# A change to a kernel

A Trainium2 kernel in raw Bass. Each change is traced through the code before it is run; then its result is given, and at the end why.

## The inputs

From the reference program:

~~~python
kernel_name = 'mk_hybrid_d1_jaxref_r8_27d63e'
~~~

The reference program's inputs, by name, type and shape:

~~~text
L0_attn_a_x: float32 [1, 2048, 128]
L0_attn_a_qkv_w: float32 [384, 128]
L0_attn_a_qkv_b: float32 [384]
L0_attn_a_proj_w: float32 [128, 128]
L0_attn_a_proj_b: float32 [128]
L0_attn_b_w_qkv: float32 [384, 128]
L0_attn_b_w_proj: float32 [128, 128]
L0_attn_b_b_proj: float32 [128]
L0_ffn_W_r: float32 [128, 128]
L0_ffn_W_k: float32 [128, 128]
L0_ffn_W_v: float32 [128, 128]
L0_ffn_mu_r: float32 [128]
L0_ffn_mu_k: float32 [128]
~~~

## The kernel

This version passes the check below. Parts that the changes do not touch are left out, as marked.

~~~python
from contextlib import ExitStack
import concourse.bass as bass
from concourse import mybir
ALU = mybir.AluOpType
ACT = mybir.ActivationFunctionType
AX = mybir.AxisListType
F32 = mybir.dt.float32
BF16 = mybir.dt.bfloat16
P = 128
N = 2048
C = 128
H = 16
D = C // H
NT = N // P
CHUNKS = 4
TPC = NT // CHUNKS
CW = N // CHUNKS
QUADS = 4
HQ = H // QUADS
UNITS = CHUNKS * QUADS
STEPS = NT
LN_EPS = 1e-5
Z_EPS = 2.0 ** -23
SCALE = float(D) ** -0.5
SL = 64
S_MAX = 32
S_C = 40
SCORE_BANKS = 3
PROBS = 12
LEAD = STEPS + 2
LAG = 2
SUMS_STEP = 2
STORE_SUMS_STEP = LAG - 1
ATT_STEP = 5
PROJ_STEP = 7
QUERY_STEPS = (9, 11)
STACK_STEPS = (14, 15)
LATE_PE = {-1: [("ht", 0)], 0: [("ht", 1)], 1: [("rk", 0)], 2: [("v", 0), ("ht", 2)], 3: [("rk", 1)], 4: [("v", 1)],
           5: [("ht3", 0)], 6: [("rk", 2)], 7: [("v", 2)], 9: [("qkv3", 0)], 11: [("ht3", 1)], 12: [("ht3", 2)]}
LATE_ACT = {-1: [("ht", 0)], 0: [("ht", 1)], 1: [("gate", 0)], 2: [("ht", 2)], 3: [("gate", 1)],
            5: [("ht3", 0)], 6: [("gate", 2)], 11: [("ht3", 1)], 12: [("ht3", 2)]}
LATE_DVE = {-3: [("stats", 4), ("apply", 4)], -2: [("stats", 5), ("apply", 5)],
            -1: [("constants", 0), ("mix", 0), ("stats", 6)], 0: [("mix", 1), ("apply", 6)], 1: [("square", 0)],
            2: [("add", 0), ("stats", 7)], 3: [("mix", 2), ("square", 1), ("apply", 7)], 4: [("add", 1), ("stats", 8)],
            6: [("square", 2), ("apply", 8)], 7: [("add", 2), ("stats", 9)], 9: [("apply", 9), ("qkv3", 0)]}
QKV3 = {i: "kvq" for i in range(CHUNKS)}
QKV3[CHUNKS - 2] = "kqv"
NORMS = [(0, i) for i in range(CHUNKS)] + [(which, i) for which in (1, 2) for i in range(CHUNKS - 1)]
NORMS += [(1, CHUNKS - 1), (2, CHUNKS - 1)] + [(3, i) for i in range(CHUNKS)]
ACT_NORMS = (0, 3)
POOL_K = 2
DVE_K = CHUNKS - POOL_K
B_PAIR = 0
B_RING = 4
B_OUT = 7
B_XT = 2
B_K, B_Q, B_V = 4, 5, 6
B_HT, B_R, B_KV, B_CTX = 0, 1, 2, 3
W_COLS = {}
for _name, _n in (("qkv", 3 * C), ("qkv_b", 3 * C), ("proj", C), ("proj_b", C), ("lin_qkv", 3 * C), ("lin_proj", C),
                  ("lin_proj_b", C), ("r", C), ("k", C), ("v", C), ("mu", 2)):
    W_COLS[_name] = (sum(n for _, n in W_COLS.values()), _n)
W_TOTAL = sum(n for _, n in W_COLS.values())
W_FIRST = 6 * C
K_COS, K_SIN, K_IDENT, K_BLOCK, K_TOTAL = 0, 64, 128, 256, 384
def beside(n, kt):
    if kt == SUMS_STEP and n > 0 and n % 2 == 0:
        return [("sums", n // 2 - 1)]
    if kt == ATT_STEP and n % QUADS == 0 and n > 0:
        return [("att", n)]
    if kt == PROJ_STEP and n % QUADS == 0 and n > 0:
        return [("proj", n)]
    if kt in QUERY_STEPS and n + 2 < UNITS:
        return [("queries", n + 2, QUERY_STEPS.index(kt))]
    if kt in STACK_STEPS and n + 1 < UNITS:
        return [("stack", n + 1, STACK_STEPS.index(kt))]
    return []
LAST_ITEM = ("att", UNITS)
def ring_places():
    keys = []
    for n in range(UNITS):
        for kt in range(STEPS):
            keys += [("scores", n, kt, h) for h in range(HQ)] + beside(n, kt)
    return keys + [LAST_ITEM]
def build(nc, x_in, w_in, k_in, out):
    ctx = ExitStack()
    with ctx:
        def sb(name, shape, dt):
            return ctx.enter_context(nc.sbuf_tensor(name, shape, dt))
        def sem(name):
            return ctx.enter_context(nc.semaphore(name))
        ps = ctx.enter_context(nc.psum_tensor("ps", [P, 8, 512], F32))
        w = sb("w", [P, W_TOTAL], F32)
        kc = sb("kc", [P, K_TOTAL], F32)
        identb = sb("identb", [P, P], BF16)
        x = sb("x", [P, NT, C], F32)
        stats = sb("stats", [P, TPC, 6], F32)
# ... lines 98 to 106 left out
        qa = sb("qa", [P, 2, HQ // 2, CW], BF16)
        qb = sb("qb", [P, 2, HQ // 2, CW], BF16)
# ... lines 109 to 114 left out
        first = first_raw[:, 0:(4 + CHUNKS + POOL_K) * 512].rearrange("p (a t c) -> p a t c", t=TPC, c=C)
# ... lines 116 to 118 left out
        qn_rows = qn_raw[:, :].bitcast(BF16).rearrange("p (t s) -> p t s", t=NT)
# ... lines 120 to 125 left out
        attT = first_raw[:, 3616:4128]
        turned = first_raw[:, 4128:4640]
        proj = first_raw[:, 4640:5152]
        def wcol(name, a=0, b=None):
            at, n = W_COLS[name]
            return w[:, at + a:at + (n if b is None else b)]
# ... lines 132 to 166 left out
        k_taken = sem("k_taken")
        qv_taken = sem("qv_taken")
        split_s = sem("k_split")
        dups_s = sem("k_repeated")
        q_split = sem("q_split")
        values_s = sem("values_ready")
        q0t_s = sem("first_queries_turned")
        q0_s = sem("first_queries_stored")
        xb_s = sem("x_with_proj_bias")
        kt_s = sem("keys_turned")
        kt_used = sem("keys_stored")
        chain = sem("dve_chain")
        late_chain = sem("dve_late_chain")
        pair_s = sem("pair_ready")
        pair_used = sem("pair_used")
        max_s = sem("max_ready")
        ring_s = sem("ring_ready")
        ring_used = sem("ring_used")
        pv_s = sem("sums_step_done")
        ot_s = sem("sums_stored")
# ... lines 187 to 200 left out
        ln_s = sem("lin_out_scaled")
        lt_s = sem("lin_out_turned")
        lta_s = sem("lin_out_stored")
        lp_s = sem("lin_proj_ready")
        lx_s = sem("lin_added")
        out_s = sem("out_written")
        block = ctx.enter_context(nc.Block())
        start_keys = [("keys", g, i) for g in range(1, QUADS) for i in range(CHUNKS - 1)]
        EARLY = len(start_keys)
        start_keys += [("keys", 1, CHUNKS - 1)] + [("queries", 1, a) for a in range(2)]
        start_keys += [("keys", g, CHUNKS - 1) for g in range(2, QUADS)] + [("stack", 0, a) for a in range(2)]
        RING0 = len(start_keys)
        place = {key: i for i, key in enumerate(start_keys + ring_places())}
        def ring(key, plus=1):
            return place[key] + plus
        def bank(key):
            return B_RING + place[key] % SCORE_BANKS
        @block.sync
        def _(sp):
            xv = x_in.rearrange("(t p) c -> p t c", p=P)
            ov = out.rearrange("(t p) c -> p t c", p=P)
            sp.dma_start(x[:, 0:TPC, :], xv[:, 0:TPC, :]).then_inc(x_in_s[0], 16)
            sp.dma_start(kc[:, :], k_in).then_inc(k_s, 16)
            sp.dma_start(w[:, 0:W_FIRST], w_in[:, 0:W_FIRST]).then_inc(w1_s, 16)
            for i in range(1, CHUNKS):
                sp.dma_start(x[:, i * TPC:(i + 1) * TPC, :], xv[:, i * TPC:(i + 1) * TPC, :]).then_inc(x_in_s[i], 16)
            sp.dma_start(w[:, W_FIRST:], w_in[:, W_FIRST:]).then_inc(w2_s, 16)
            for i in range(CHUNKS):
                sp.wait_ge(xf_s, CHUNKS + i + 1)
                sp.dma_start(ov[:, i * TPC:(i + 1) * TPC, :], x[:, i * TPC:(i + 1) * TPC, :]).then_inc(out_s, 16)
            sp.wait_ge(out_s, 16 * CHUNKS)
        @block.gpsimd
        def _(pool):
            links = [0]
            def link(ins):
                links[0] += 1
                ins.then_inc(pool_chain, 1)
                pool.wait_ge(pool_chain, links[0])
            def pads(raw):
                words = raw[:, :].rearrange("p (g s) -> p g s", s=SL // 2)
                pool.memset(words[:, :, S_MAX // 2:S_C // 2], 0.0)
                return pool.memset(words[:, :, (S_C + 16) // 2:], 0.0)
            def root(q):
                pool.wait_ge(stats_s, q + 1)
# ... lines 245 to 278 left out
            def split(z, to_, first_slots, second_slots, third_slot):
                z = z.rearrange("p t (h d) -> p t h d", h=H)
                for slots in (first_slots, second_slots):
                    for at in slots:
                        ins = pool.tensor_copy(to_[:, :, :, at:at + D], z)
                    link(ins)
                    part = to_[:, :, :, slots[0]:slots[0] + D]
                    if slots is first_slots:
                        link(pool.tensor_tensor(z, z, part, ALU.subtract))
                return pool.tensor_tensor(to_[:, :, :, third_slot:third_slot + D], z, part, ALU.subtract)
            def stack_q(i):
                pool.wait_ge(qv_taken, 2 * i + 1)
                link(rotate(qraw[:, i], i, 0))
                split(qraw[:, i], qn[:, i * TPC:(i + 1) * TPC], (0, 8, S_C), (16, 24), S_C + 8).then_inc(q_split, 1)
            def stack_k(i):
                pool.wait_ge(k_taken, i + 1)
                if i > DVE_K:
                    pool.wait_ge(split_s, i)
                z = kraw_pool[:, i - DVE_K]
                link(rotate(z, i, 1))
                pool.wait_ge(split_s, i)
                split(z, kn[:, i * TPC:(i + 1) * TPC], (0,), (8,), S_C).then_inc(split_s, 1)
# ... lines 301 to 318 left out
            for i in range(1, CHUNKS):
                pool.wait_ge(q_split, i)
                if i == 1:
                    pool.wait_ge(split_s, CHUNKS)
# ... lines 323 to 335 left out
        def _(act):
            def store_ht(q, dst, bank=B_OUT):
                act.wait_ge(xt_s, q + 1)
                act.activation(dst, ps[:, bank, :], ACT.Copy).then_inc(ht_s, 1)
            def apply_norm(q):
                i = NORMS[q][1]
                act.wait_ge(rstd_s, q + 1)
                if q >= 2:
                    act.wait_ge(xt_s, q - 1)
                for t in range(TPC):
                    ins = act.activation(xn[:, q % 2, t, :], x[:, i * TPC + t, :], ACT.Identity,
                                         bias=shift[:, q % CHUNKS, t:t + 1], scale=rstd[:, q % CHUNKS, t:t + 1])
                ins.then_inc(xn_s, 1)
            def store_k(i):
                act.wait_ge(k_mm, i + 1)
                act.activation(kraw_pool[:, i - DVE_K], ps[:, B_K, :].rearrange("p (t c) -> p t c", t=TPC),
                               ACT.Copy).then_inc(k_taken, 1)
            def store_qv(i):
                act.wait_ge(qv_mm, 2 * i + 1)
                act.activation(qraw[:, i], ps[:, B_Q, :].rearrange("p (t c) -> p t c", t=TPC),
                               ACT.Copy).then_inc(qv_taken, 1)
                act.wait_ge(qv_mm, 2 * i + 2)
                to = vt[:, i * TPC:(i + 1) * TPC, :, :].rearrange("p t (a b h) s -> p (t a) b h s", a=2, b=2)
                of = ps[:, B_V, :].rearrange("p (t b h d) -> p t b h d", b=2, h=HQ, d=D)
                for b in range(2):
                    ins = act.activation(to[:, :, b, :, 16 * b:16 * b + D], of[:, :, b], ACT.Copy)
                ins.then_inc(qv_taken, 1)
            def repeats(i):
                act.wait_ge(split_s, i + 1)
                t = slice(i * TPC, (i + 1) * TPC)
                k = kn[:, t, :, :]
                for to, of in ((16, 0), (24, 8), (S_C + 8, 0)):
                    last = act.activation(k[:, :, :, to:to + D], k[:, :, :, of:of + D], ACT.Copy)
                last.then_inc(dups_s, 1)
            def keys_of(bank, g, i):
                src = ps[:, bank, :].bitcast(BF16).rearrange("p (a n) -> p a n", a=2)
                return act.activation(kb[:, 2 * g:2 * g + 2, i * CW:(i + 1) * CW], src, ACT.Copy)
            def first_keys(i):
                act.wait_ge(kt_s, i + 1)
                keys_of(B_OUT, 0, i).then_inc(kt_used, 1)
            def first_queries():
                act.wait_ge(q0t_s, 1)
                src = ps[:, B_PAIR, :].bitcast(BF16).rearrange("p (a n) -> p a n", a=2)
                act.activation(qa[:, 0, :, :], src, ACT.Copy).then_inc(q0_s, 1)
            def first_ht(i):
                store_ht(i, ht0[:, 1 + i * CW:1 + (i + 1) * CW], B_XT + i % 2)
            apply_norm(0)
            apply_norm(1)
# ... lines 384 to 394 left out
            act.wait_ge(k_taken, DVE_K)
            store_k(2)
            store_qv(2)
            repeats(1)
            first_keys(1)
            store_k(3)
            store_qv(3)
            repeats(2)
            first_keys(2)
            def store_queries(n, a):
                act.wait_ge(ring_s, ring(("queries", n, a)))
                src = ps[:, bank(("queries", n, a)), 0:CW // 2].bitcast(BF16)
                act.activation(qa[:, n % 2, a, :], src, ACT.Copy).then_inc(ring_used, 1)
            def store_stack(n, a):
                act.wait_ge(ring_s, ring(("stack", n, a)))
                src = ps[:, bank(("stack", n, a)), 0:CW // 2].bitcast(BF16)
                act.activation(qb[:, n % 2, a, :], src, ACT.Copy).then_inc(ring_used, 1)
            def store_beside(key):
                what, n = key[:2]
                if what == "queries":
                    store_queries(n, key[2])
                elif what == "stack":
                    store_stack(n, key[2])
                else:
                    act.wait_ge(ring_s, ring(key))
                    of = ps[:, bank(key), :]
                    if what == "sums":
                        if n == 0:
                            act.wait_ge(q_split, CHUNKS)
                        ins = act.activation(turned, of, ACT.Copy)
                    elif what == "att":
                        ins = act.activation(attT, of, ACT.Copy)
                    else:
                        ins = act.activation(proj, of, ACT.Copy)
                    ins.then_inc(ring_used, 1)
            def store_sums(m):
                act.wait_ge(pv_s, (2 * m + 2) * STEPS)
                act.activation(ot[:, m % 2, :], ps[:, B_OUT, :], ACT.Copy).then_inc(ot_s, 1)
            def step(n, kt):
                g = n * STEPS + kt
                for h in range(HQ):
                    key = ("scores", n, kt, h)
                    act.wait_ge(ring_s, ring(key))
                    j = g * HQ + h
                    if h == 0 and g >= PROBS // HQ:
                        act.wait_ge(pv_s, g - PROBS // HQ + 1)
                    act.activation(probs[:, j % PROBS, :], ps[:, bank(key), :], ACT.Exp,
                                   scale=SCALE).then_inc(ring_used, 1)
                    if h == 1 and kt == STORE_SUMS_STEP and n >= 1 and n % 2 == 0:
                        store_sums(n // 2 - 1)
                for key in beside(n, kt):
                    store_beside(key)
                if n >= UNITS - 2:
                    for job, i in LATE_ACT.get((n - UNITS + 1) * STEPS + kt, ()):
                        if job == "gate":
                            gate_r(i)
                        else:
                            late_ht(1 if job == "ht" else 2, i)
            def late_ht(norm, i):
                dst = ht0 if norm == 2 else ht1
                store_ht(NORMS.index((norm, i)), dst[:, 1 + i * CW:1 + (i + 1) * CW], B_OUT if norm == 3 else B_HT)
            def gate_r(i):
                act.wait_ge(r_s, i + 1)
                if i >= 2:
                    act.wait_ge(xf_s, i - 1)
                act.activation(sg[:, i % 2, :], ps[:, B_R, :], ACT.Tanh, scale=0.5).then_inc(sg_s, 1)
            for key in start_keys:
                if key == start_keys[EARLY]:
                    repeats(CHUNKS - 1)
                    first_keys(CHUNKS - 1)
                if key[0] == "keys":
                    act.wait_ge(ring_s, ring(key))
                    keys_of(bank(key), *key[1:]).then_inc(ring_used, 1)
                elif key[0] == "queries":
                    store_queries(*key[1:])
                else:
                    store_stack(*key[1:])
            for n in range(UNITS):
                for kt in range(STEPS):
                    step(n, kt)
            store_sums(UNITS // 2 - 1)
            store_beside(LAST_ITEM)
            late_ht(1, CHUNKS - 1)
            gate_r(CHUNKS - 1)
            late_ht(2, CHUNKS - 1)
            def ffn(i):
# ... lines 481 to 491 left out
            def store_att3(i):
                act.wait_ge(lt_s, i + 1)
                act.activation(att3[:, i % 2, :], ps[:, 4 + i % 2, :], ACT.Copy).then_inc(lta_s, 1)
            def last_norm(i):
                apply_norm(NORMS.index((3, i)))
# ... lines 497 to 513 left out
        def _(pe):
            pe.wait_ge(k_s, 16)
            pe.wait_ge(identb_s, 1)
            def turn_xn(q, bank=B_OUT, free=None):
                pe.wait_ge(xn_s, q + 1)
                free = q if free is None else free
                if free > 0:
                    pe.wait_ge(ht_s, free)
                for t in range(TPC):
                    last = pe.transpose(ps[:, bank, t * P:(t + 1) * P], xn[:, q % 2, t, :], ident)
                last.then_inc(xt_s, 1)
            def qkv(i, part):
# ... lines 526 to 531 left out
                if i >= 1:
                    pe.wait_ge(free, i if part == 0 else 2 * i - 2 + part)
                for t in range(TPC):
                    tile = i * TPC + t
                    last = pe.matmul(ps[:, bank, t * C:(t + 1) * C], ht0[:, 1 + tile * P:1 + (tile + 1) * P],
                                     wcol("qkv", m * C, (m + 1) * C), start=True, stop=True)
                last.then_inc(ready, 1)
            def turn_keys(bank, g, i):
                dst = ps[:, bank, :].bitcast(BF16)
                for a in range(2):
                    for t in range(TPC):
                        src = kn_rows[:, i * TPC + t, 2 * SL * (2 * g + a):2 * SL * (2 * g + a + 1)]
                        at = a * CW + t * P
                        last = pe.transpose(dst[:, at:at + P], src, identb[:, :])
                return last
            def first_keys(i):
                pe.wait_ge(dups_s, i + 1)
                if i == 0:
                    pe.wait_ge(pads_s, 1)
                else:
                    pe.wait_ge(kt_used, i)
                turn_keys(B_OUT, 0, i).then_inc(kt_s, 1)
            def first_queries():
                pe.wait_ge(q_split, 1)
                dst = ps[:, B_PAIR, :].bitcast(BF16)
                for a in range(2):
                    for t in range(TPC):
                        at = a * CW + t * P
                        last = pe.transpose(dst[:, at:at + P], qn_rows[:, t, 2 * SL * a:2 * SL * (a + 1)], identb[:, :])
                last.then_inc(q0t_s, 1)
            def first_turn(i):
                turn_xn(i, B_XT + i % 2, i - 1)
# ... lines 564 to 567 left out
            first_turn(2)
            first_turn(3)
            first_keys(0)
            first_queries()
            for part in range(3):
                qkv(2, part)
            def ring_free(key):
                if ring(key, 1 - SCORE_BANKS) > 0:
                    pe.wait_ge(ring_used, ring(key, 1 - SCORE_BANKS))
            def turn_q(key):
                _, n, a = key
                ring_free(key)
                if key[0] == "queries":
                    pe.wait_ge(q_split, n // QUADS + 1)
                dst = ps[:, bank(key), :].bitcast(BF16)
                h = SL * (HQ * (n % QUADS) + 2 * a)
                for t in range(TPC):
                    last = pe.transpose(dst[:, t * P:(t + 1) * P], qn_rows[:, TPC * (n // QUADS) + t, h:h + 2 * SL],
                                        identb[:, :])
                last.then_inc(ring_s, 1)
            def max_scores(g, pr):
                n, s = divmod(g, STEPS)
                j, t = divmod(s, TPC)
                if g > 0:
                    pe.wait_ge(pair_used, 2 * g - 1 + pr)
                for odd in range(2):
                    rows = slice(SL * odd, SL * odd + SL)
                    last = pe.matmul(ps[:, B_PAIR + 2 * pr + odd, :], qa[rows, n % 2, pr, t * P:(t + 1) * P],
                                     kb[rows, 2 * (n % QUADS) + pr, j * CW:(j + 1) * CW], start=True, stop=True)
                last.then_inc(pair_s, 1)
            def sums(g):
                n, kt = divmod(g, STEPS)
                if kt == 0 and n >= 1 and n % 2 == 0:
                    pe.wait_ge(ot_s, n // 2)
                pe.wait_ge(ring_used, ring(("scores", n, kt, HQ - 1)))
                for h in range(HQ):
                    j = g * HQ + h
                    last = pe.matmul(ps[32 * h:32 * h + 32, B_OUT, :], vt[:, kt, HQ * (n % QUADS) + h, :],
                                     probs[:, j % PROBS, :], start=(kt == 0 and n % 2 == 0),
                                     stop=(kt == STEPS - 1 and n % 2 == 1))
                last.then_inc(pv_s, 1)
            def turn_sums(m):
                key = ("sums", m)
                pe.wait_ge(ot_s, m + 1)
                ring_free(key)
                for t in range(TPC):
                    last = pe.transpose(ps[:, bank(key), t * P:(t + 1) * P], ot[:, m % 2, t * P:(t + 1) * P], ident)
                last.then_inc(ring_s, 1)
            def turn_attn(key):
                pe.wait_ge(attn_s, key[1] // 2)
                ring_free(key)
                for t in range(TPC):
                    last = pe.transpose(ps[:, bank(key), t * P:(t + 1) * P], attn[:, t, :], ident)
                last.then_inc(ring_s, 1)
            def project(key):
                pe.wait_ge(ring_used, ring(("att", key[1])))
                ring_free(key)
                for t in range(TPC):
                    last = pe.matmul(ps[:, bank(key), t * P:(t + 1) * P], attT[:, t * P:(t + 1) * P],
                                     wcol("proj"), start=True, stop=True)
                last.then_inc(ring_s, 1)
            def do_beside(key):
                what, n = key[:2]
                if what == "sums":
                    turn_sums(n)
                elif what == "att":
                    turn_attn(key)
                elif what == "proj":
                    project(key)
                else:
                    if what == "stack":
                        pe.wait_ge(max_s, n + 1)
                    turn_q(key)
            def scores(n, kt, heads):
                for h in heads:
                    key = ("scores", n, kt, h)
                    ring_free(key)
                    rows = slice(SL * (h % 2), SL * (h % 2) + SL)
                    pe.matmul(ps[:, bank(key), :], kb[rows, 2 * (n % QUADS) + h // 2, kt * P:(kt + 1) * P],
                              qb[rows, n % 2, h // 2, :], start=True, stop=True).then_inc(ring_s, 1)
            def step(n, kt):
                g = n * STEPS + kt
                ahead = g + LEAD
                if ahead < UNITS * STEPS:
                    if ahead % STEPS == 0:
                        pe.wait_ge(ring_used, ring(("queries", ahead // STEPS, 1)))
                    max_scores(ahead, 0)
                scores(n, kt, (0, 1))
                if g >= LAG:
                    sums(g - LAG)
                if ahead < UNITS * STEPS:
                    max_scores(ahead, 1)
                scores(n, kt, (2, 3))
                for key in beside(n, kt):
                    do_beside(key)
                if n >= UNITS - 2:
                    for job in LATE_PE.get((n - UNITS + 1) * STEPS + kt, ()):
                        late_job(*job)
            def natural(bank, groups, width=P):
                for t in range(TPC):
                    for m, (z, at, wt) in enumerate(groups):
                        last = pe.matmul(ps[:, bank, t * width:(t + 1) * width], z[:, at + t * P:at + (t + 1) * P],
                                         wt, start=(m == 0), stop=(m == len(groups) - 1))
                return last
            def products_rk(q, i, r_bank, k_bank):
                pe.wait_ge(mix_s, 2 * q + 1)
                pe.matmul(ps[:, k_bank, :], wcol("k"), xk[:, i % 2, :], start=True, stop=True).then_inc(kk_s, 1)
                pe.wait_ge(mix_s, 2 * q + 2)
                natural(r_bank, ((xr[:, i % 2, :], 0, wcol("r")),)).then_inc(r_s, 1)
            def late_job(job, i):
                if job == "ht":
                    if i == 0:
                        pe.wait_ge(pair_used, 2 * UNITS * STEPS)
                    elif i == CHUNKS - 1:
                        pe.wait_ge(q3a_s, 2)
                    turn_xn(NORMS.index((1, i)), B_HT)
                elif job == "rk":
                    if i >= 1:
                        pe.wait_ge(sg_s, i)
                        pe.wait_ge(xf_s, i)
                    if i == CHUNKS - 1:
                        pe.wait_ge(kv3a_s, 2)
                    products_rk(i, i, B_R, B_KV)
                elif job == "v":
                    pe.wait_ge(ks_s, i + 1)
                    natural(B_KV, ((ks[:, i % 2, :], 0, wcol("v")),)).then_inc(v_s, 1)
                elif job == "ht3":
                    if i >= 1:
                        pe.wait_ge(q3a_s, 3 if i == CHUNKS - 1 else 1)
                    turn_xn(NORMS.index((2, i)), B_HT)
                elif job == "qkv3":
                    ffns = CHUNKS if i >= CHUNKS - 2 else CHUNKS - 1
                    pe.wait_ge(ht_s, NORMS.index(((2, 0), (2, 2), (1, 3), (2, 3))[i]) + 1)
                    at = 1 + i * CW
                    for what in QKV3[i]:
                        if what == "q":
                            pe.matmul(ps[:, B_HT, :], wcol("lin_qkv", 0, C), ht0[:, at:at + CW], start=True,
                                      stop=True).then_inc(q3_s, 1)
                            continue
                        if what == "k":
                            if i >= 1:
                                pe.wait_ge(kv3a_s, i)
                            pe.wait_ge(sg_s, ffns)
                        else:
                            pe.wait_ge(xf_s, ffns)
                        m, bank = (1, B_R) if what == "k" else (2, B_KV)
                        natural(bank, ((ht0, at, wcol("lin_qkv", m * C, (m + 1) * C)),)).then_inc(kv3_s, 1)
                else:
                    pe.wait_ge(kv3a_s, i + 1)
                    for t in range(TPC):
                        last = pe.matmul(ps[:, B_CTX, 0:C + 1], kn3[:, i % 2, t, :], vn3[:, i % 2, t, 0:C + 1],
                                         start=(i == 0 and t == 0), stop=(i == CHUNKS - 1 and t == TPC - 1))
                    last.then_inc(ctx_s, 1)
            items = iter(start_keys)
            def turn_next():
                key = next(items)
                if key[0] != "keys":
                    turn_q(key)
                    return
                ring_free(key)
                turn_keys(bank(key), *key[1:]).then_inc(ring_s, 1)
            pe.wait_ge(q0_s, 1)
            pe.wait_ge(ht_s, CHUNKS)
            KEYS_AT = (0, 5, 11)
            for s in range(LEAD):
                if s < STEPS and s % TPC == 0:
                    pe.wait_ge(kt_used, s // TPC + 1)
                if s == STEPS:
                    pe.wait_ge(ring_used, ring(("queries", 1, 1)))
                for pr in range(2):
                    max_scores(s, pr)
                if s in KEYS_AT:
                    first_keys(1 + KEYS_AT.index(s))
                if 1 <= s <= 3:
                    qkv(3, s - 1)
                if s == KEYS_AT[1]:
                    pe.wait_ge(k_taken, CHUNKS)
                    pe.wait_ge(qv_taken, 2 * CHUNKS)
                if KEYS_AT[1] <= s < STEPS:
                    turn_next()
                    if s < KEYS_AT[1] + EARLY - (KEYS_AT[2] - KEYS_AT[1]):
                        turn_next()
                elif s == LEAD - 2:
                    pe.wait_ge(max_s, 1)
                    for a in range(2):
                        turn_next()
            pe.wait_ge(values_s, CHUNKS)
            pe.wait_ge(w2_s, 16)
            pe.wait_ge(ring_used, RING0)
            for n in range(UNITS):
                for kt in range(STEPS):
                    step(n, kt)
            for g in range(UNITS * STEPS - LAG, UNITS * STEPS):
                sums(g)
            pe.wait_ge(ot_s, UNITS // 2)
            for t in range(TPC):
                last = pe.transpose(ps[:, B_OUT, t * P:(t + 1) * P], ot[:, (UNITS // 2 - 1) % 2, t * P:(t + 1) * P], ident)
            last.then_inc(last_s, 1)
            do_beside(LAST_ITEM)
            pe.wait_ge(ring_used, ring(LAST_ITEM))
            for t in range(TPC):
                last = pe.matmul(ps[:, B_OUT, t * P:(t + 1) * P], attT[:, t * P:(t + 1) * P], wcol("proj"),
                                 start=True, stop=True)
            last.then_inc(last_s, 1)
# ... lines 772 to 774 left out
            def ffn_rk(i):
                q = CHUNKS + i
                b = 3 * (i % 2)
                if i >= 2:
                    pe.wait_ge(sg_s, q - 1)
                    pe.wait_ge(ks_s, q - 1)
                products_rk(q, i, b, b + 1)
            def ffn_v(i):
                q = CHUNKS + i
                pe.wait_ge(ks_s, q + 1)
                pe.wait_ge(xf_s, q - 1)
                natural(2 + 3 * (i % 2), ((ks[:, i % 2, :], 0, wcol("v")),)).then_inc(v_s, 1)
            pe.wait_ge(ctxm_s, 1)
            def lin_out(i):
                if i >= 2:
                    pe.wait_ge(ln_s, i - 1)
                for t in range(TPC):
                    last = pe.matmul(ps[:, 2 * (i % 2) + t // 2, (t % 2) * 256:(t % 2) * 256 + C + H],
                                     qt[:, i * CW + t * P:i * CW + (t + 1) * P], ctxm, start=True, stop=True)
                last.then_inc(lo_s, 1)
            def lin_turn(i):
                pe.wait_ge(ln_s, i + 1)
                if i >= 2:
                    pe.wait_ge(lta_s, i - 1)
                for t in range(TPC):
                    last = pe.transpose(ps[:, 4 + i % 2, t * P:(t + 1) * P], at3[:, i % 2, t, :], ident)
                last.then_inc(lt_s, 1)
            def lin_proj(i):
                pe.wait_ge(lta_s, i + 1)
                if i >= 1:
                    pe.wait_ge(lx_s, i)
                natural(6, ((att3[:, i % 2, :], 0, wcol("lin_proj")),)).then_inc(lp_s, 1)
            def turn_last(i):
                turn_xn(NORMS.index((3, i)))
# ... lines 809 to 831 left out
        def _(dve):
            links = [0]
            def link(ins):
                links[0] += 1
                ins.then_inc(chain, 1)
                dve.wait_ge(chain, links[0])
            dve.wait_ge(k_s, 16)
            dve.tensor_copy(identb[:, :], ident).then_inc(identb_s, 1)
            late_links = [0]
            def late_link(ins):
                late_links[0] += 1
                ins.then_inc(late_chain, 1)
                dve.wait_ge(late_chain, late_links[0])
# ... lines 845 to 855 left out
            def ln_apply(q, i):
                dve.wait_ge(rstd_s, q + 1)
                dve.wait_ge(stats_s, q + 1)
                if q >= 2:
                    dve.wait_ge(xt_s, q - 1)
                for t in range(TPC):
                    ins = dve.tensor_scalar(xn[:, q % 2, t, :], x[:, i * TPC + t, :], mv[:, q % CHUNKS, t, 0:1],
                                            rstd[:, q % CHUNKS, t:t + 1], ALU.subtract, ALU.mult)
                ins.then_inc(xn_s, 1)
            def stack_k(i):
                dve.wait_ge(k_mm, i + 1)
                dve.wait_ge(w1_s, 16)
                if i >= 1:
                    dve.wait_ge(q_split, 1)
                bias = wcol("qkv_b", C, 2 * C).unsqueeze(1).broadcast_to([P, TPC, C])
                dve.tensor_tensor(kraw, ps[:, B_K, :].rearrange("p (t c) -> p t c", t=TPC), bias,
                                  ALU.add).then_inc(k_taken, 1)
                dve.wait_ge(k_taken, i + 1)
                rotate(kraw, i)
                split(kn[:, i * TPC:(i + 1) * TPC], (0,), (8,), S_C).then_inc(split_s, 1)
            def stack_first_q():
                dve.wait_ge(qv_taken, 1)
                dve.wait_ge(split_s, 1)
                dve.wait_ge(pads_s, 2)
                q = qraw[:, 0]
                bias = wcol("qkv_b", 0, C).unsqueeze(1).broadcast_to([P, TPC, C])
                link(dve.tensor_tensor(q, q, bias, ALU.add))
                rotate(q, 0)
                split(qn[:, 0:TPC], (0, 8, S_C), (16, 24), S_C + 8).then_inc(q_split, 1)
            def rotate(z, i):
                v = z.rearrange("p t (g j two) -> p t g j two", g=H, two=2)
# ... lines 887 to 899 left out
            def split(to_, first_slots, second_slots, third_slot):
                z = krot.rearrange("p t (h d) -> p t h d", h=H)
                for slots in (first_slots, second_slots):
                    for at in slots:
                        ins = dve.tensor_copy(to_[:, :, :, at:at + D], z)
                    link(ins)
                    part = to_[:, :, :, slots[0]:slots[0] + D]
                    if slots is first_slots:
                        link(dve.tensor_tensor(z, z, part, ALU.subtract))
                return dve.tensor_tensor(to_[:, :, :, third_slot:third_slot + D], z, part, ALU.subtract)
            def take_x(i):
                dve.wait_ge(x_in_s[i], 16)
                ln_stats(i, i)
# ... lines 913 to 918 left out
            def take_max(g):
                n, s = divmod(g, STEPS)
                j, t = divmod(s, TPC)
                for pr in range(2):
                    dve.wait_ge(pair_s, 2 * g + pr + 1)
                    dve.tensor_reduce(mpart[:, n % 2, t, 2 * pr:2 * pr + 2, j],
                                      ps[:, B_PAIR + 2 * pr:B_PAIR + 2 * pr + 2, :],
                                      AX.X, ALU.max).then_inc(pair_used, 1)
                if s == STEPS - 1:
                    put_max(n)
            def put_max(n):
                q = n % QUADS
                dve.wait_ge(pair_used, 2 * (n + 1) * STEPS)
                link(dve.tensor_reduce(negm[:, :, :], mpart[:, n % 2], AX.X, ALU.max, negate=True))
                tiles = slice(TPC * (n // QUADS), TPC * (n // QUADS) + TPC)
                slot = qn[:, tiles, HQ * q:HQ * q + HQ, S_MAX]
                link(dve.tensor_copy(slot, negm[:, :, :]))
                dve.tensor_tensor(qn[:, tiles, HQ * q:HQ * q + HQ, S_MAX + 1], negm[:, :, :], slot,
                                  ALU.subtract).then_inc(max_s, 1)
            def scale_sums(m):
                if m < UNITS // 2 - 1:
                    dve.wait_ge(ring_used, ring(("sums", m)))
                    of = turned
                else:
# ... lines 943 to 952 left out
            def add_proj(n):
                if n < UNITS:
                    dve.wait_ge(ring_used, ring(("proj", n)))
                    of = proj
                else:
                    dve.wait_ge(last_s, 2)
                    of = ps[:, B_OUT, :]
                dve.wait_ge(xb_s, 1)
                i = n // QUADS - 1
                tiles = x[:, i * TPC:(i + 1) * TPC, :]
                dve.tensor_tensor(tiles, tiles, of.rearrange("p (t c) -> p t c", t=TPC), ALU.add).then_inc(x1_s, 1)
            def step(n, kt):
                ahead = n * STEPS + kt + LEAD
                if ahead < UNITS * STEPS:
                    take_max(ahead)
                if kt == SUMS_STEP + 1 and n >= 1 and n % 2 == 0:
                    scale_sums(n // 2 - 1)
                if kt == PROJ_STEP + 1 and n >= 1 and n % QUADS == 0:
                    add_proj(n)
                if n >= UNITS - 2:
                    for job, i in LATE_DVE.get((n - UNITS + 1) * STEPS + kt, ()):
                        late_job(job, i)
            def late_constants():
                dve.wait_ge(q_split, CHUNKS)
                dve.wait_ge(ring_used, last_stack)
                dve.memset(ht1[:, 0:1], 0.0)
                dve.memset(vn3[:, :, :, C:C + 1], 1.0).then_inc(late_s, 1)
                dve.wait_ge(late_s, 1)
            def mix(q, i):
                dve.wait_ge(ht_s, NORMS.index((1 if q < CHUNKS else 3, i)) + 1)
                if q >= 1:
                    dve.wait_ge(mix_s, 2 * q)
                if q >= 2:
                    dve.wait_ge(r_s, q - 1)
                h, before_ = ht1[:, 1 + i * CW:1 + (i + 1) * CW], ht1[:, i * CW:(i + 1) * CW]
                late_link(dve.tensor_tensor(diff, h, before_, ALU.subtract))
                dve.scalar_tensor_tensor(xk[:, i % 2, :], diff, wcol("mu", 1, 2), before_, ALU.mult,
                                         ALU.add).then_inc(mix_s, 1)
                dve.scalar_tensor_tensor(xr[:, i % 2, :], diff, wcol("mu", 0, 1), before_, ALU.mult,
                                         ALU.add).then_inc(mix_s, 1)
            def gate_add(q, i, bank):
                t = slice(i * TPC, (i + 1) * TPC)
                dve.wait_ge(sg_s, q + 1)
                dve.wait_ge(v_s, q + 1)
                late_link(dve.scalar_tensor_tensor(vs, sg[:, i % 2, :], 1.0, ps[:, bank, :], ALU.add, ALU.mult))
                dve.scalar_tensor_tensor(x[:, t, :], vs.rearrange("p (t c) -> p t c", t=TPC), 0.5, x[:, t, :],
                                         ALU.mult, ALU.add).then_inc(xf_s, 1)
                dve.wait_ge(xf_s, q + 1)
            def late_job(job, i):
                if job == "constants":
                    late_constants()
                elif job == "stats":
                    ln_stats(i, NORMS[i][1], late_link)
                elif job == "apply":
                    ln_apply(i, NORMS[i][1])
                elif job == "mix":
                    mix(i, i)
                elif job == "square":
                    dve.wait_ge(kk_s, i + 1)
                    if i >= 2:
                        dve.wait_ge(v_s, i - 1)
                    late_link(dve.tensor_scalar(kr, ps[:, B_KV, :], 0.0, None, ALU.max))
                    dve.tensor_tensor(ks[:, i % 2, :], kr, kr, ALU.mult).then_inc(ks_s, 1)
                elif job == "add":
                    gate_add(i, i, B_KV)
                else:
                    if i >= 2:
                        dve.wait_ge(ctx_s, i - 1)
                    for what in QKV3[i]:
                        if what == "q":
                            dve.wait_ge(q3_s, i + 1)
                            dve.tensor_scalar(qt[:, i * CW:(i + 1) * CW], ps[:, B_HT, :], 0.0, None,
                                              ALU.max).then_inc(q3a_s, 1)
                        elif what == "k":
                            dve.wait_ge(kv3_s, 2 * i + 1)
                            dve.tensor_scalar(kn3[:, i % 2, :, :], ps[:, B_R, :].rearrange("p (t c) -> p t c", t=TPC),
                                              0.0, None, ALU.max)
                        else:
                            dve.wait_ge(kv3_s, 2 * i + 2)
                            dve.tensor_copy(vn3[:, i % 2, :, 0:C],
                                            ps[:, B_KV, :].rearrange("p (t c) -> p t c", t=TPC)).then_inc(kv3a_s, 1)
            last_stack = ring(("stack", UNITS - 1, 1))
            for g in range(LEAD):
                take_max(g)
            for n in range(UNITS):
                for kt in range(STEPS):
                    step(n, kt)
            scale_sums(UNITS // 2 - 1)
            add_proj(UNITS)
            dve.wait_ge(x1_s, CHUNKS)
            q = NORMS.index((1, CHUNKS - 1))
            ln_stats(q, CHUNKS - 1, late_link)
            late_job("qkv3", 1)
            ln_apply(q, CHUNKS - 1)
            for job in ("mix", "square", "add"):
                late_job(job, CHUNKS - 1)
            q = NORMS.index((2, CHUNKS - 1))
            ln_stats(q, CHUNKS - 1, late_link)
            late_job("qkv3", 2)
# ... lines 1052 to 1055 left out
            late_link(dve.tensor_copy(ksum, ps[:, B_CTX, C:C + 1]))
            heads = block_mask.rearrange("p (h d) -> p h d", h=H)[:, :, 0]
            dve.tensor_scalar(ctxm[:, C:C + H], heads, ksum, None, ALU.mult).then_inc(ctxm_s, 1)
            def lin_scale(i):
                dve.wait_ge(lo_s, i + 1)
# ... lines 1061 to 1070 left out
            def lin_add(i):
                t = slice(i * TPC, (i + 1) * TPC)
                dve.wait_ge(lp_s, i + 1)
                if i == 0:
                    dve.wait_ge(xb_s, 2)
                dve.tensor_tensor(x[:, t, :], x[:, t, :], ps[:, 6, :].rearrange("p (t c) -> p t c", t=TPC),
                                  ALU.add).then_inc(lx_s, 1)
                dve.wait_ge(lx_s, i + 1)
                ln_stats(3 * CHUNKS + i, i, late_link)
# ... lines 1080 to 1091 left out
def rope_tables():
    import numpy as np
    inv = (np.float32(1.0) / np.float32(10000.0) ** (np.arange(0, D, 2, dtype=np.float32) / np.float32(D))).astype(np.float32)
    freqs = (np.arange(N, dtype=np.float32)[:, None] * inv[None, :]).astype(np.float32)
    def lay(z):
        return z.astype(np.float32).reshape(NT, P, D // 2).transpose(1, 0, 2).reshape(P, NT * D // 2)
    return lay(np.cos(freqs.astype(np.float64))), lay(np.sin(freqs.astype(np.float64)))
def kernel(**inputs):
# ... lines 1100 to 1102 left out
    g = {k: np.asarray(v) for k, v in inputs.items()}
    def rows(v):
        return np.broadcast_to(v[None, :], (P, v.shape[0]))
    parts = {
# ... lines 1107 to 1119 left out
    args = [nc.dram_tensor(n, a.shape, mybir.dt.from_np(a.dtype), kind="ExternalInput").ap() for n, a in arrays.items()]
    out = nc.dram_tensor("out_dram", (N, C), F32, kind="ExternalOutput").ap()
# ... lines 1122 to 1125 left out
~~~

## The check

Each version is built for the chip and then run in the instruction-level simulator with its race detector on. The run must end, and the outputs must be finite and agree with the reference within bounds. A version can fail by a data race, a semaphore race, a deadlock, NaN or inf, wrong values, a read of memory that it has not written, or a refusal by the build. The simulator fills memory that was never written with NaN and refuses most reads of bytes that still belong to an earlier tile.

## Change 1, to the kernel above

~~~diff
--- before.py
+++ after.py
@@ -27,14 +27,12 @@
 S_C = 40
 SCORE_BANKS = 3
 PROBS = 12
-LEAD = STEPS + 2
+LEAD = STEPS + 4
 LAG = 2
 SUMS_STEP = 2
 STORE_SUMS_STEP = LAG - 1
 ATT_STEP = 5
 PROJ_STEP = 7
-QUERY_STEPS = (9, 11)
-STACK_STEPS = (14, 15)
 LATE_PE = {-1: [("ht", 0)], 0: [("ht", 1)], 1: [("rk", 0)], 2: [("v", 0), ("ht", 2)], 3: [("rk", 1)], 4: [("v", 1)],
            5: [("ht3", 0)], 6: [("rk", 2)], 7: [("v", 2)], 9: [("qkv3", 0)], 11: [("ht3", 1)], 12: [("ht3", 2)]}
 LATE_ACT = {-1: [("ht", 0)], 0: [("ht", 1)], 1: [("gate", 0)], 2: [("ht", 2)], 3: [("gate", 1)],
@@ -70,10 +68,6 @@
         return [("att", n)]
     if kt == PROJ_STEP and n % QUADS == 0 and n > 0:
         return [("proj", n)]
-    if kt in QUERY_STEPS and n + 2 < UNITS:
-        return [("queries", n + 2, QUERY_STEPS.index(kt))]
-    if kt in STACK_STEPS and n + 1 < UNITS:
-        return [("stack", n + 1, STACK_STEPS.index(kt))]
     return []
 LAST_ITEM = ("att", UNITS)
 def ring_places():
@@ -173,6 +167,8 @@
         q0t_s = sem("first_queries_turned")
         q0_s = sem("first_queries_stored")
         xb_s = sem("x_with_proj_bias")
+        queries_s = sem("queries_turned")
+        stacks_s = sem("queries_with_max_turned")
         kt_s = sem("keys_turned")
         kt_used = sem("keys_stored")
         chain = sem("dve_chain")
@@ -207,8 +203,7 @@
         block = ctx.enter_context(nc.Block())
         start_keys = [("keys", g, i) for g in range(1, QUADS) for i in range(CHUNKS - 1)]
         EARLY = len(start_keys)
-        start_keys += [("keys", 1, CHUNKS - 1)] + [("queries", 1, a) for a in range(2)]
-        start_keys += [("keys", g, CHUNKS - 1) for g in range(2, QUADS)] + [("stack", 0, a) for a in range(2)]
+        start_keys += [("keys", g, CHUNKS - 1) for g in range(1, QUADS)]
         RING0 = len(start_keys)
         place = {key: i for i, key in enumerate(start_keys + ring_places())}
         def ring(key, plus=1):
@@ -225,6 +220,24 @@
             for i in range(1, CHUNKS):
                 sp.dma_start(x[:, i * TPC:(i + 1) * TPC, :], xv[:, i * TPC:(i + 1) * TPC, :]).then_inc(x_in_s[i], 16)
             sp.dma_start(w[:, W_FIRST:], w_in[:, W_FIRST:]).then_inc(w2_s, 16)
+            def turn_queries(dst, n):
+                g = n % QUADS
+                for t in range(TPC):
+                    rows = qn_rows[:, TPC * (n // QUADS) + t, SL * HQ * g:SL * HQ * (g + 1)]
+                    yield sp.dma_start_transpose(dst[:, n % 2, :, t * P:(t + 1) * P], rows)
+            sp.wait_ge(q_split, 1)
+            for dma in turn_queries(qa, 1):
+                dma.then_inc(queries_s, 16)
+            for n in range(UNITS):
+                sp.wait_ge(max_s, n + 1)
+                if n >= 2:
+                    sp.wait_ge(ring_used, ring(("scores", n - 2, STEPS - 1, HQ - 1)))
+                for dma in turn_queries(qb, n):
+                    dma.then_inc(stacks_s, 16)
+                if n + 2 < UNITS:
+                    sp.wait_ge(q_split, (n + 2) // QUADS + 1)
+                    for dma in turn_queries(qa, n + 2):
+                        dma.then_inc(queries_s, 16)
             for i in range(CHUNKS):
                 sp.wait_ge(xf_s, CHUNKS + i + 1)
                 sp.dma_start(ov[:, i * TPC:(i + 1) * TPC, :], x[:, i * TPC:(i + 1) * TPC, :]).then_inc(out_s, 16)
@@ -401,32 +414,19 @@
             store_qv(3)
             repeats(2)
             first_keys(2)
-            def store_queries(n, a):
-                act.wait_ge(ring_s, ring(("queries", n, a)))
-                src = ps[:, bank(("queries", n, a)), 0:CW // 2].bitcast(BF16)
-                act.activation(qa[:, n % 2, a, :], src, ACT.Copy).then_inc(ring_used, 1)
-            def store_stack(n, a):
-                act.wait_ge(ring_s, ring(("stack", n, a)))
-                src = ps[:, bank(("stack", n, a)), 0:CW // 2].bitcast(BF16)
-                act.activation(qb[:, n % 2, a, :], src, ACT.Copy).then_inc(ring_used, 1)
             def store_beside(key):
                 what, n = key[:2]
-                if what == "queries":
-                    store_queries(n, key[2])
-                elif what == "stack":
-                    store_stack(n, key[2])
+                act.wait_ge(ring_s, ring(key))
+                of = ps[:, bank(key), :]
+                if what == "sums":
+                    if n == 0:
+                        act.wait_ge(q_split, CHUNKS)
+                    ins = act.activation(turned, of, ACT.Copy)
+                elif what == "att":
+                    ins = act.activation(attT, of, ACT.Copy)
                 else:
-                    act.wait_ge(ring_s, ring(key))
-                    of = ps[:, bank(key), :]
-                    if what == "sums":
-                        if n == 0:
-                            act.wait_ge(q_split, CHUNKS)
-                        ins = act.activation(turned, of, ACT.Copy)
-                    elif what == "att":
-                        ins = act.activation(attT, of, ACT.Copy)
-                    else:
-                        ins = act.activation(proj, of, ACT.Copy)
-                    ins.then_inc(ring_used, 1)
+                    ins = act.activation(proj, of, ACT.Copy)
+                ins.then_inc(ring_used, 1)
             def store_sums(m):
                 act.wait_ge(pv_s, (2 * m + 2) * STEPS)
                 act.activation(ot[:, m % 2, :], ps[:, B_OUT, :], ACT.Copy).then_inc(ot_s, 1)
@@ -452,6 +452,8 @@
                             late_ht(1 if job == "ht" else 2, i)
             def late_ht(norm, i):
                 dst = ht0 if norm == 2 else ht1
+                if (norm, i) == (1, 0):
+                    act.wait_ge(stacks_s, 16 * TPC * UNITS)
                 store_ht(NORMS.index((norm, i)), dst[:, 1 + i * CW:1 + (i + 1) * CW], B_OUT if norm == 3 else B_HT)
             def gate_r(i):
                 act.wait_ge(r_s, i + 1)
@@ -462,13 +464,8 @@
                 if key == start_keys[EARLY]:
                     repeats(CHUNKS - 1)
                     first_keys(CHUNKS - 1)
-                if key[0] == "keys":
-                    act.wait_ge(ring_s, ring(key))
-                    keys_of(bank(key), *key[1:]).then_inc(ring_used, 1)
-                elif key[0] == "queries":
-                    store_queries(*key[1:])
-                else:
-                    store_stack(*key[1:])
+                act.wait_ge(ring_s, ring(key))
+                keys_of(bank(key), *key[1:]).then_inc(ring_used, 1)
             for n in range(UNITS):
                 for kt in range(STEPS):
                     step(n, kt)
@@ -574,17 +571,6 @@
             def ring_free(key):
                 if ring(key, 1 - SCORE_BANKS) > 0:
                     pe.wait_ge(ring_used, ring(key, 1 - SCORE_BANKS))
-            def turn_q(key):
-                _, n, a = key
-                ring_free(key)
-                if key[0] == "queries":
-                    pe.wait_ge(q_split, n // QUADS + 1)
-                dst = ps[:, bank(key), :].bitcast(BF16)
-                h = SL * (HQ * (n % QUADS) + 2 * a)
-                for t in range(TPC):
-                    last = pe.transpose(dst[:, t * P:(t + 1) * P], qn_rows[:, TPC * (n // QUADS) + t, h:h + 2 * SL],
-                                        identb[:, :])
-                last.then_inc(ring_s, 1)
             def max_scores(g, pr):
                 n, s = divmod(g, STEPS)
                 j, t = divmod(s, TPC)
@@ -632,13 +618,11 @@
                     turn_sums(n)
                 elif what == "att":
                     turn_attn(key)
-                elif what == "proj":
+                else:
                     project(key)
-                else:
-                    if what == "stack":
-                        pe.wait_ge(max_s, n + 1)
-                    turn_q(key)
             def scores(n, kt, heads):
+                if kt == 0 and heads[0] == 0:
+                    pe.wait_ge(stacks_s, 16 * TPC * (n + 1))
                 for h in heads:
                     key = ("scores", n, kt, h)
                     ring_free(key)
@@ -650,7 +634,7 @@
                 ahead = g + LEAD
                 if ahead < UNITS * STEPS:
                     if ahead % STEPS == 0:
-                        pe.wait_ge(ring_used, ring(("queries", ahead // STEPS, 1)))
+                        pe.wait_ge(queries_s, 16 * TPC * (ahead // STEPS))
                     max_scores(ahead, 0)
                 scores(n, kt, (0, 1))
                 if g >= LAG:
@@ -721,9 +705,6 @@
             items = iter(start_keys)
             def turn_next():
                 key = next(items)
-                if key[0] != "keys":
-                    turn_q(key)
-                    return
                 ring_free(key)
                 turn_keys(bank(key), *key[1:]).then_inc(ring_s, 1)
             pe.wait_ge(q0_s, 1)
@@ -733,7 +714,7 @@
                 if s < STEPS and s % TPC == 0:
                     pe.wait_ge(kt_used, s // TPC + 1)
                 if s == STEPS:
-                    pe.wait_ge(ring_used, ring(("queries", 1, 1)))
+                    pe.wait_ge(queries_s, 16 * TPC)
                 for pr in range(2):
                     max_scores(s, pr)
                 if s in KEYS_AT:
@@ -743,13 +724,9 @@
                 if s == KEYS_AT[1]:
                     pe.wait_ge(k_taken, CHUNKS)
                     pe.wait_ge(qv_taken, 2 * CHUNKS)
-                if KEYS_AT[1] <= s < STEPS:
+                if KEYS_AT[1] <= s < KEYS_AT[1] + RING0 - (KEYS_AT[2] - KEYS_AT[1]):
                     turn_next()
                     if s < KEYS_AT[1] + EARLY - (KEYS_AT[2] - KEYS_AT[1]):
-                        turn_next()
-                elif s == LEAD - 2:
-                    pe.wait_ge(max_s, 1)
-                    for a in range(2):
                         turn_next()
             pe.wait_ge(values_s, CHUNKS)
             pe.wait_ge(w2_s, 16)
@@ -974,7 +951,7 @@
                         late_job(job, i)
             def late_constants():
                 dve.wait_ge(q_split, CHUNKS)
-                dve.wait_ge(ring_used, last_stack)
+                dve.wait_ge(stacks_s, 16 * TPC * UNITS)
                 dve.memset(ht1[:, 0:1], 0.0)
                 dve.memset(vn3[:, :, :, C:C + 1], 1.0).then_inc(late_s, 1)
                 dve.wait_ge(late_s, 1)
@@ -1031,7 +1008,6 @@
                             dve.wait_ge(kv3_s, 2 * i + 2)
                             dve.tensor_copy(vn3[:, i % 2, :, 0:C],
                                             ps[:, B_KV, :].rearrange("p (t c) -> p t c", t=TPC)).then_inc(kv3a_s, 1)
-            last_stack = ring(("stack", UNITS - 1, 1))
             for g in range(LEAD):
                 take_max(g)
             for n in range(UNITS):
~~~

### Trace

1. Hunks in order.
- Constants: `LEAD` goes from 18 to 20; `QUERY_STEPS` and `STACK_STEPS` go.
- `beside`: no queries or stack keys, so the ring places of the main loop shift.
- New semaphores `queries_s`, `stacks_s`.
- `start_keys`: only "keys" entries remain; `EARLY` and `RING0` are recomputed.
- sync block: `dma_start_transpose` from `qn_rows` into `qa`, `qb`, four per unit, 16 each.
- act: `store_queries` and `store_stack` go, `store_beside` is flattened, `late_ht(1, 0)` waits `stacks_s`, and the start loop stores keys only.
- pe: `turn_q` goes; `scores`, `step` and the start loop wait on `stacks_s` and `queries_s`; the range of `turn_next` changes.
- dve: `late_constants` waits `stacks_s`; `last_stack` goes.

2. `start_keys` by hand. The first line gives g = 1..3 and i = 0..2, so `EARLY` = 9. The new line adds (1,3), (2,3), (3,3), so `RING0` = 12. Before, the list held 9 + 1 + 2 + 2 + 2 = 16 entries. Main-loop places start at 12. Each place is still consumed in order by PE and ACT, provided that all twelve start items are issued.

3. DMA transposes. `rows` is [128, 256] bf16 and the destination slice is [128, 2, 128], two 128-blocks. PE's old path put columns `h:h + 2 * SL` at `qa[:, n % 2, a, :]` with h advancing 128 per a, the same arrangement. The element is 2 bytes, the destination is SBUF, the partition dim is 128 and the issuer is SP, a HWDGE engine, all of which the Trainium skill's DMA page asks of a DMA transpose. Only SP transposes, so there is one stream. How the builder folds the 3-D destination is not visible; it stays open.

4. Do the sources exist? Queries 1 read chunk 0 of `qn` after `q_split` >= 1, and `stack_first_q` waits `pads_s` >= 2 before its split, so the pads are written too. Stack n waits `max_s` >= n + 1, the increment on the last write of `put_max(n)`. The S_MAX slots of unit n + 2 are written by `put_max(n + 2)`, behind the pairs that PE issues after its `queries_s` wait. These reads have writers.

5. Overwrites. `qb[n % 2]` is rewritten after `ring_used` reaches the last score of unit n - 2, whose exp read the matmul's result; that orders the matmul reads. `qa[n % 2]` for n + 2 is rewritten after `max_s` >= n + 1, which needs all pairs of unit n. Both buffers are protected.

6. Can increments of `stacks_s` mix? Stack n + 1 needs `max_s` >= n + 2, hence pair 16n + 31, which PE issues at g = 16n + 11, after the wait `16 * TPC * (n + 1)` at g = 16n. For n = 0: pair 31 at g = 11, after the wait for 64. The new LEAD closes this one.

7. Can increments of `queries_s` mix? Queries 2 are issued after `max_s` >= 1, needing pairs 0..15. PE waits `queries_s` >= 64 only at s = 16. SP never waits for queries 1 itself. So on some schedule queries 2 are in flight while queries 1 are not known to be complete, and the 64 could be reached by a mixture. The Trainium skill's DMA page says that completion is not FIFO per issuing engine and that two in-flight DMAs sharing a semaphore can pass a wait early. The same shape recurs at wait 64m with queries m + 1. This is a possible fault; in time, queries 1 are issued far earlier, after the first `q_split`.

8. Removed waits in the start loop. The old wait at s = 16 on `ring_used` also covered keys (1, 0), read by `max_scores(16..19)` with n = 1, j = 0. Now `turn_next` for place 8 waits `ring_used` >= 6 through `ring_free`, which covers place 0. That read remains ordered, if place 8 is turned before s = 16.

9. How many items does the loop turn? The outer condition is `KEYS_AT[1] <= s < KEYS_AT[1] + RING0 - (KEYS_AT[2] - KEYS_AT[1])`. That is 5 <= s < 5 + 12 - 6 = 11. The inner second call runs when s < 5 + 9 - 6 = 8.
- s = 5, 6, 7: two each, places 0..5.
- s = 8, 9, 10: one each, places 6, 7, 8.
- s = 11..19: none.
The total is 9, not 12. The old range was s = 5..15: 11 calls plus 3 doubles made 14, and the removed `elif s == LEAD - 2` gave two more, 16 in all. The old constants balanced; the new bound falls three short. Step 8 holds, since place 8 is turned at s = 10.

10. Is there another caller of `turn_next`? The printed PE code calls it only in this loop. After it come `pe.wait_ge(values_s, CHUNKS)`, `pe.wait_ge(w2_s, 16)` and `pe.wait_ge(ring_used, RING0)`, i.e. 12. Left-out PE lines are before and after this region, not within the start loop.

11. Follow ACT. It stores places 0..8, bringing `ring_used` to 9. At `start_keys[EARLY]` = index 9 it runs `repeats(3)` and `first_keys(3)`, which PE serves at s = 11. Then `act.wait_ge(ring_s, ring(key))` wants 10. `ring_s` stands at 9, as PE made nine increments. The next increment of `ring_s` would come from `scores(0, 0, ...)`, behind PE's wait for `ring_used` >= 12. ACT alone increments `ring_used`. PE waits for ACT, ACT for PE: a cycle on every schedule.

12. Would PE stop earlier? At s = 16 it needs `queries_s` >= 64, which SP supplies independently. DVE serves pairs 0..19, so the loop to s = 19 ends. PE reaches the stuck wait, and DVE then waits for pair 20 for ever.

13. LEAD elsewhere: `ahead` = 255 falls at g = 235 (n = 14, kt = 11), before the "ht" 0 job at index -1, so banks 0..3 are free as before. In the steady state, stack n needs pair 16n + 15 and PE has issued up to 16n + 19; no further cycle appears.

14. Weighing. The missing three key turns stop PE and ACT in the start phase with certainty. The `queries_s` mixture is real as a missing order, but depends on how DMA completions are judged; it could be reported around s = 16, just before the stall. The certain one leads: the forecast is a deadlock, with PE at `ring_used` >= 12 and ACT at `ring_s` >= 10.

Verdict before the run: it deadlocks (chance of passing: 3 in 100).

### Result

The version failed with a semaphore race.

~~~text
SemaphoreRace: SP (I-70) increments semaphore 126:queries_turned from 64 to 80 and is not ordered after PE (I-3372)'s wait for it >= 64, which can be met by SP (I-60) (incremented it to 16), SP (I-61) (incremented it to 32), SP (I-62) (incremented it to 48), SP (I-63) (incremented it to 64) and also by SP (I-61) (incremented it to 32), SP (I-62) (incremented it to 48), SP (I-63) (incremented it to 64) and this update: on hardware the wait may pass after either.
~~~

## Trying a fix

Step 7 found it: I-60 to I-63 are queries 1, counted by PE's wait (I-3372) for 64, and I-70 belongs to queries 2. SP must wait for the earlier group. Steps 9 to 11 found the other fault: nine of twelve key turns, so the bound must become 14.

~~~diff
--- before.py
+++ after.py
@@ -237,4 +237,5 @@
                 if n + 2 < UNITS:
                     sp.wait_ge(q_split, (n + 2) // QUADS + 1)
+                    sp.wait_ge(queries_s, 16 * TPC * (n + 1))
                     for dma in turn_queries(qa, n + 2):
                         dma.then_inc(queries_s, 16)
@@ -725,5 +726,5 @@
                     pe.wait_ge(k_taken, CHUNKS)
                     pe.wait_ge(qv_taken, 2 * CHUNKS)
-                if KEYS_AT[1] <= s < KEYS_AT[1] + RING0 - (KEYS_AT[2] - KEYS_AT[1]):
+                if KEYS_AT[1] <= s < KEYS_AT[2] + RING0 - EARLY:
                     turn_next()
                     if s < KEYS_AT[1] + EARLY - (KEYS_AT[2] - KEYS_AT[1]):
~~~

Before queries n + 2, SP has issued 64(n + 1) on `queries_s`, so its wait ends and orders later increments after those counted. Steps 5 to 13 make nine calls plus three doubles, twelve turns; the last three follow `first_keys(3)` at s = 11. `stacks_s` is ordered through `max_s`. The remaining risks are the 3-D transpose destination and aliases in left-out lines that relied on `last_stack`; passing is more likely than not. Chance of passing: 77 in 100.

The patched version passed the check.

The pass bears out both edits together; neither was run alone, and the patched version was not run on a chip. The new wait cures the mixture for all later query groups too, as it runs for every `n + 2 < UNITS`. It gives up having two query groups in flight. "SP must wait for the earlier group" is too strong: one semaphore per half of `qa` would also do. `stacks_s` needs no mending.

## Why change 1 failed

The Trainium skill's DMA page decides it: completion is not FIFO per issuing engine, and in-flight DMAs that share a semaphore can fill each other's count. `max_s` and `q_split` order the issue of queries 2 after other work, never after the landing of queries 1. By that page a chip could let `max_scores` read `qa[:, 1]` early. Before the change no DMA served the queries: ACT stored them and raised `ring_used` in its own order.

The trace in hindsight. Step 7 found the real cause, down to the 64 and the mixture of queries 1 and 2. Step 14 ranked it wrongly, calling it dependent "on how DMA completions are judged" and saying "The certain one leads".

The assumption was that a race existing on some schedule is less certain than a stall. The check objects to missing order, and everything that the first transpose of queries 2 needs is supplied: pairs 0..15 bring `max_s` to 1, and no PE instruction past s = 15 is required. Step 14 itself placed the race around s = 16, ahead of `pe.wait_ge(ring_used, RING0)`.

Steps 9 to 11 recount correctly, but the first run stopped before that stall, and no run showed it alone. The patched version removes it together with the race. Step 6's clearance of `stacks_s` holds on a recount, but its "The new LEAD closes this one" gives a wrong reason: with `LEAD` at 18, PE would issue pair 16n + 31 at g = 16n + 13, also after the wait at g = 16n.

To carry over. When DMA loads share one completion semaphore, check that the issue of the next load is ordered after the consumer's wait for the previous one, or after the increments which that wait counts. Place that race on the program's path before ranking a later deadlock above it.
